# A change to a kernel

A Trainium2 kernel in raw Bass. Each change is traced through the code before it is run; then its result is given, and at the end why.

## The inputs

From the reference program:

~~~python
kernel_name = 'mk_flamingo_gated_d1_seqx_r4_434a43'
~~~

The reference program's inputs, by name, type and shape:

~~~text
x: float32 [2, 1024, 256]
ctx_1024: float32 [2, 64, 256]
mask_1x1xSxS2_fk1: float32 [1, 1, 1024, 64]
g_xattn: float32 [1]
g_ffn: float32 [1]
L0_xattn_Wq: float32 [256, 256]
L0_xattn_bq: float32 [256]
L0_xattn_Wk: float32 [256, 256]
L0_xattn_bk: float32 [256]
L0_xattn_Wv: float32 [256, 256]
L0_xattn_bv: float32 [256]
L0_xattn_Wo: float32 [256, 256]
L0_xattn_bo: float32 [256]
L0_ffn_W_fc: float32 [1024, 256]
L0_ffn_b_fc: float32 [1024]
L0_ffn_A_fc: float32 [16, 256]
L0_ffn_B_fc: float32 [1024, 16]
L0_ffn_W_proj: float32 [256, 1024]
L0_ffn_b_proj: float32 [256]
L0_ffn_A_proj: float32 [16, 1024]
L0_ffn_B_proj: float32 [256, 16]
~~~

## The kernel

This version passes the check below. Parts that the changes do not touch are left out, as marked.

~~~python
from contextlib import ExitStack
import concourse.bass as bass
from concourse import mybir
F32 = mybir.dt.float32
F32R = mybir.dt.float32r
BF16 = mybir.dt.bfloat16
ALU = mybir.AluOpType
ACT = mybir.ActivationFunctionType
AX_X = mybir.AxisListType.X
ABSMAX = bass.bass_isa.ReduceOp.absmax
P = 128
NEG = -1000000000.0
EPS = 1e-5
QMAX = 127.0
ROUNDER = 1.5 * 2.0**23
LORA_SCALING = 2.0
HIDDEN_SLOTS = 4
SHIFT_SLOTS = 4
LAG = 3
T2_FIRST = 5
EARLY = 2
V_BLOCKS_AT = 5
EXP_AND_LN = "natural_log_exp_and_others"
def before_loop():
    return ([("biasT", 0), ("ctxT", 1), ("kT", 2)] + [(("xT", k), 4 + k) for k in range(2)] + [("v", 4)]
            + [(("q", m), 6 + m) for m in range(2)])
def weight_products():
    names = ("wfcT0", "wfcT1", "bfcT0", "bfcT1", "aT", "bprojT")
    return [(name, 6 + n % 2) for n, name in enumerate(names)]
def round_products(first, last):
    order = []
    if not first:
        order.append(("t2", 3))
    for u in range(8):
        order.append((("scores", u), u % 2))
        if u >= LAG:
            order.append((("shiftT", u - LAG), 2 + (u - LAG) % 2))
    order += [(("o", 0), 4), (("den", 0), 5)]
    order += [(("shiftT", u), 2 + u % 2) for u in range(8 - LAG, 8)]
    order += [(("o", 1), 4), (("den", 1), 5)]
    order += weight_products() if first else [(("down", t), 6 + t % 2) for t in range(4)]
    if not last:
        order += [(("xT", k), k) for k in range(2)]
    order += [(("proj", t), (4, 5, 2, 3)[t]) for t in range(4)]
    if not last:
        order += [(("q", m), m) for m in range(2)]
    order += [(("x2T", k), 4 + k) for k in range(2)] + [("lora1", 2)]
    order += [(("up", f), (6, 7, 0, 1, 4, 5, 6, 7)[f]) for f in range(8)]
    if first:
        order += [("wprojT0", 2), ("wprojT1", 2)]
    return order
def after_loop():
    return [("t2", 3)] + [(("down", t), (6, 7, 4, 5)[t]) for t in range(4)]
def flamingo_block(nc, x, ctx, mask, g_xattn, g_ffn, Wq, bq, Wk, bk, Wv, bv, Wo, bo,
                   W_fc, b_fc, A_fc, B_fc, W_proj, b_proj, A_proj, B_proj, out):
    NB, S, D = x.shape
    KC = ctx.shape[1]
    DH = 16
    H = D // DH
    F = W_fc.shape[0]
    R = A_fc.shape[0]
    KD = D // P
    HH = H // KD
    PAIRS = HH // 2
    HP = P // 2
    QUADS = H // 4
    FC = F // P
    T = 4
    N = T * P
    C = S // N
    CHUNKS = NB * C
    UNITS = KD * T
    SCORE_SCALE = float(DH) ** -0.5
    assert D == 256 and KC == 64 and C == 2 and NB * KC == P and F == 1024 and UNITS == 8 and 4 * DH == HP
    parts, bases, at = {}, {}, [0] * 8
    for name, order, times in (("before", before_loop(), 1), ("first", round_products(True, False), 1),
                               ("body", round_products(False, False), CHUNKS - 2),
                               ("last", round_products(False, True), 1), ("after", after_loop(), 1)):
        uses, place = [0] * 8, {}
        for key, bank in order:
            place[key] = (bank, uses[bank])
            uses[bank] += 1
        parts[name], bases[name] = place, (list(at), uses)
        at = [a + times * n for a, n in zip(at, uses)]
    def bank_of(part, key):
        return parts[part][key][0]
    def prior_uses(part, key, i=0):
        bank, use = parts[part][key]
        base, per_round = bases[part]
        if part == "body":
            return (i - 1) * per_round[bank] + (base[bank] + use)
        return base[bank] + use
    def nth(chunk, per_chunk, k=0):
        return chunk * per_chunk + (k + 1)
    with ExitStack() as stack:
        def sb(name, shape, dt=F32):
            return stack.enter_context(nc.sbuf_tensor(name, shape, dt))
        def sem(name):
            return stack.enter_context(nc.semaphore(name))
        ident = sb("ident", [P, P])
        ident_bf = sb("ident_bf", [P, P], BF16)
        head_rows = sb("head_rows", [P, HH])
        quad_rows = sb("quad_rows", [P, 4])
        pair_ones = sb("pair_ones", [P, 2 * DH])
        epsilon = sb("epsilon", [P, 1])
        minus_half = sb("minus_half", [P, 1])
        wq_sb, wk_sb, wv_sb, wo_sb = (sb(n, [P, KD, D]) for n in ("wq_sb", "wk_sb", "wv_sb", "wo_sb"))
        BIASES = KD + QUADS + FC
        bias_rows, bias_cols = sb("bias_rows", [BIASES, P]), sb("bias_cols", [P, BIASES])
        bq_cols, bk_cols, bfc_cols = bias_cols[:, 0:KD], bias_cols[:, KD:KD + QUADS], bias_cols[:, KD + QUADS:]
        bv_sb, bo_gated, bproj_gated = (sb(n, [P, D]) for n in ("bv_sb", "bo_gated", "bproj_gated"))
        gates, gates_tanh = sb("gates", [P, 2]), sb("gates_tanh", [P, 2])
        mask_neg = sb("mask_neg", [P, S // P, KC])
        ctx_sb = sb("ctx_sb", [P, D])
        ctxT = sb("ctxT", [P, KD, NB, KC])
        ctxT_twice = sb("ctxT_twice", [P, KD, NB, 2, KC])
        kT = sb("kT", [P, QUADS, NB, KC])
        kT_hi, kT_lo = sb("kT_hi", [P, QUADS, NB, KC], F32R), sb("kT_lo", [P, QUADS, NB, KC])
        k_hi, k_lo = (sb(n, [P, NB, QUADS, 4, KC], F32R) for n in ("k_hi", "k_lo"))
        v_twice = sb("v_twice", [P, NB, D])
        wfc_sb, wproj_sb = sb("wfc_sb", [P, FC, D]), sb("wproj_sb", [P, KD, F])
        wfcT = sb("wfcT", [P, KD, F], F32R)
        wprojT = sb("wprojT", [P, FC, D], F32R)
        wmax, wmax_all = sb("wmax", [P, 2]), sb("wmax_all", [P, 2])
        wscale, wscale_inv, lora_gain = sb("wscale", [P, 2]), sb("wscale_inv", [P, 2]), sb("lora_gain", [P, 2])
        ffn_gain = sb("ffn_gain", [P, 1])
        LR = 2 * 2 * 2 * R
        LOW = slice(LR // 2, LR)
        afc_sb = sb("afc_sb", [R, D])
        aT = sb("aT", [P, KD + FC, 2, 2, 2, R], F32R)
        afcT, aprojT = (aT[:, blocks].rearrange("p f g c b r -> p f (g c b r)") for blocks in (slice(0, KD), slice(KD, KD + FC)))
        bfc_lora, bfc_parts = sb("bfc_lora", [P, FC, R]), sb("bfc_parts", [P, FC, 4, 2, R], F32R)
        bfcT = sb("bfcT", [LR, F], F32R)
        aproj_sb = sb("aproj_sb", [R, F])
        bproj_lora, bproj_parts = sb("bproj_lora", [P, KD, R]), sb("bproj_parts", [P, KD, 4, 2, R], F32R)
        bprojT = sb("bprojT", [LR, D], F32R)
        x_sb = sb("x_sb", [P, T, D])
        x2 = sb("x2", [P, T, D])
        out_sb = sb("out_sb", [P, T, D])
        stats, moments = sb("stats", [P, 2, T, 6]), sb("moments", [P, 2, T, 2])
        var_eps, rstd = sb("var_eps", [P, 2, T]), sb("rstd", [P, 2, T])
        normed = sb("normed", [P, 2, T, D])
        xnT = sb("xnT", [P, KD, N])
        qT = sb("qT", [P, QUADS, N], F32R)
        v_blocks = sb("v_blocks", [P, H // 2, 2, DH])
        shifted = sb("shifted", [P, SHIFT_SLOTS, HH, KC])
        row_max = sb("row_max", [P, SHIFT_SLOTS, HH])
        probsT = sb("probsT", [P, KD, PAIRS, N])
        den_ln = sb("den_ln", [P, N])
        wfc_room = wfc_sb[:].rearrange("p f d -> p (f d)").rearrange("p (k n) -> p k n", n=N)
        oT, den_guess, den_fix = wfc_room[:, 0:KD], wfc_room[:, KD], wfc_room[:, KD + 1]
        x2T_hi, x2T_lo = sb("x2T_hi", [P, KD, N], F32R), sb("x2T_lo", [P, KD, N], F32R)
        t1, t2 = sb("t1", [LR, N], F32R), sb("t2", [LR, N], F32R)
        hidden = sb("hidden", [P, HIDDEN_SLOTS, N])
        wfc_int = hidden[:].rearrange("p s n -> p (s n)").bitcast(BF16)[:, 0:FC * D].rearrange("p (f d) -> p f d", d=D)
        wproj_int = probsT[:, 1].rearrange("p j n -> p (j n)").bitcast(BF16)[:, 0:KD * F]\
            .rearrange("p (k f) -> p k f", f=F)
        h_hi, h_lo = sb("h_hi", [P, FC, N], F32R), sb("h_lo", [P, FC, N], F32R)
        ps = stack.enter_context(nc.psum_tensor("ps", [P, 8, 512], F32))
        bank_full = [sem(f"bank_full{k}") for k in range(8)]
        bank_free = [sem(f"bank_free{k}") for k in range(8)]
        ctx_loaded, k_loaded, v_loaded = sem("ctx_loaded"), sem("k_loaded"), sem("v_loaded")
        q_loaded, wo_loaded = sem("q_loaded"), sem("wo_loaded")
        bias_loaded, rows_loaded, mask_loaded = sem("bias_loaded"), sem("rows_loaded"), sem("mask_loaded")
        gates_loaded, wfc_loaded, wproj_loaded = sem("gates_loaded"), sem("wfc_loaded"), sem("wproj_loaded")
        lora_loaded, x_loaded, stored = sem("lora_loaded"), sem("x_loaded"), sem("stored")
        idents_zeroed, consts_ready, pair_ones_ready = sem("idents_zeroed"), sem("consts_ready"), sem("pair_ones_ready")
        bias_ready, ctxT_ready, ctxT_twice_ready = sem("bias_ready"), sem("ctxT_ready"), sem("ctxT_twice_ready")
        gates_ready, biases_gated = sem("gates_ready"), sem("biases_gated")
        kT_ready, kT_split, k_hi_ready, k_lo_ready = sem("kT_ready"), sem("kT_split"), sem("k_hi_ready"), sem("k_lo_ready")
        vector_step, pool_step = sem("vector_step"), sem("pool_step")
        wmax_ready, wmax_reduced, wscale_ready = sem("wmax_ready"), sem("wmax_reduced"), sem("wscale_ready")
        weights_rounded, weights_clipped, wint_ready = sem("weights_rounded"), sem("weights_clipped"), sem("wint_ready")
        lora_gain_ready, lora_prepared = sem("lora_gain_ready"), sem("lora_prepared")
        v_blocks_ready = sem("v_blocks_ready")
        stats_ready, moments_ready, var_eps_ready, rstd_ready, normed_ready = (
            [sem(f"{name}{n}") for n in range(2)] for name in
            ("stats_ready", "moments_ready", "var_eps_ready", "rstd_ready", "normed_ready"))
        stats_waited = sem("stats_waited")
        qhi_ready, qT_ready = sem("qhi_ready"), sem("qT_ready")
        max_ready, shifted_ready = sem("max_ready"), sem("shifted_ready")
        den_ln_ready, den_guessed, oT_ready = sem("den_ln_ready"), sem("den_guessed"), sem("oT_ready")
        x_bo_ready, x2_b_ready = sem("x_bo_ready"), sem("x2_b_ready")
        x2hi_ready, t1hi_ready = sem("x2hi_ready"), sem("t1hi_ready")
        hidden_ready, h_hi_ready, h_split = sem("hidden_ready"), sem("h_hi_ready"), sem("h_split")
        t2hi_ready = sem("t2hi_ready")
        def wait_full(engine, part, key, i=0):
            engine.wait_ge(bank_full[bank_of(part, key)], prior_uses(part, key, i) + 1)
        def wait_read(engine, part, key, i=0):
            engine.wait_ge(bank_free[bank_of(part, key)], prior_uses(part, key, i) + 1)
        def bank(part, key):
            return ps[:, bank_of(part, key)]
        def freed(part, key):
            return bank_free[bank_of(part, key)]
# ... lines 195 to 198 left out
        def _(sp):
# ... lines 200 to 216 left out
            def store(j):
                part = "body" if j + 1 < CHUNKS - 1 else "last" if j + 1 < CHUNKS else "after"
                for t in range(T):
                    wait_read(sp, part, ("down", t), j + 1)
                    sp.dma_start(out_tiles[j * T + t], out_sb[:, t]).then_inc(stored, 16)
            for j in range(1, CHUNKS):
# ... lines 223 to 230 left out
        def _(pool):
            steps = [0]
            def step(instruction):
                steps[0] += 1
                instruction.then_inc(pool_step, 1)
                pool.wait_ge(pool_step, steps[0])
# ... lines 237 to 252 left out
            def inverse_deviation(j, n):
                pool.wait_ge(moments_ready[n], nth(j, 1))
                nc.gpsimd.tensor_tensor(var_eps[:, n], moments[:, n, :, 1],
                                        epsilon[:].broadcast_to([P, T]), ALU.add).then_inc(var_eps_ready[n], 1)
                pool.wait_ge(var_eps_ready[n], nth(j, 1))
                nc.gpsimd.tensor_tensor(rstd[:, n], var_eps[:, n],
                                        minus_half[:].broadcast_to([P, T]), ALU.pow).then_inc(rstd_ready[n], 1)
            def add_gated_bias(dst, src, bias, ready, tiles=range(T)):
                for t in tiles:
                    last = nc.gpsimd.tensor_tensor(dst[:, t], src[:, t], bias[:], ALU.add)
                    if t == T - 1:
                        last.then_inc(ready, 1)
            def keys_low(e):
                nc.gpsimd.tensor_tensor(k_lo[:, e], kT_lo[:, :, e].unsqueeze(2).broadcast_to([P, QUADS, 4, KC]),
                                        quad_rows[:].unsqueeze(1).unsqueeze(3).broadcast_to([P, QUADS, 4, KC]),
                                        ALU.mult).then_inc(k_lo_ready, 1)
            def largest_weight(n):
                pool.wait_ge(wmax_ready, n + 1)
                nc.gpsimd.partition_all_reduce(wmax_all[:, n:n + 1], wmax[:, n:n + 1], P, ABSMAX)\
                    .then_inc(wmax_reduced, 1)
            def round_weights(n):
                flat = (wfc_sb, wproj_sb)[n][:].rearrange("p a d -> p (a d)")
                pool.wait_ge(wscale_ready, n + 1)
                nc.gpsimd.tensor_scalar(flat, flat, wscale_inv[:, n:n + 1], ROUNDER, ALU.mult, ALU.add)\
                    .then_inc(weights_rounded, 1)
            def prepare_lora():
                pool.wait_ge(lora_loaded, 16 * 4)
                pool.wait_ge(lora_gain_ready, 1)
                nc.gpsimd.tensor_scalar(afc_sb[:], afc_sb[:], lora_gain[0:R, 0:1], 0.0, ALU.mult, ALU.add)
                bproj_copies = bproj_lora[:].unsqueeze(2).broadcast_to([P, KD, 4, R])
                bfc_copies = bfc_lora[:].unsqueeze(2).broadcast_to([P, FC, 4, R])
                nc.gpsimd.tensor_scalar(bproj_parts[:, :, :, 0], bproj_copies, 1.0, 0.0, ALU.mult, ALU.add)
                step(nc.gpsimd.tensor_scalar(bfc_parts[:, :, :, 0], bfc_copies, 1.0, 0.0, ALU.mult, ALU.add))
                nc.gpsimd.tensor_tensor(bproj_parts[:, :, :, 1], bproj_copies, bproj_parts[:, :, :, 0].bitcast(F32),
                                        ALU.subtract)
                nc.gpsimd.tensor_tensor(bfc_parts[:, :, :, 1], bfc_copies, bfc_parts[:, :, :, 0].bitcast(F32),
                                        ALU.subtract).then_inc(lora_prepared, 1)
# ... lines 290 to 295 left out
            def take_round(part, i):
                def shift(u):
                    slot = u % SHIFT_SLOTS
                    pool.wait_ge(max_ready, nth(i, UNITS, u))
                    nc.gpsimd.tensor_tensor(shifted[:, slot], shifted[:, slot],
                                            row_max[:, slot].unsqueeze(2).broadcast_to([P, HH, KC]), ALU.subtract)\
                        .then_inc(shifted_ready, 1)
# ... lines 303 to 325 left out
                for f in range(FC):
                    key = ("up", f)
                    pool.wait_ge(hidden_ready, nth(i, FC, f))
                    pool.sem_inc(freed(part, key), 1)
# ... lines 330 to 335 left out
            with pool.Fori(1, CHUNKS - 1) as i:
                take_round("body", i)
            take_round("last", CHUNKS - 1)
        @block.scalar
        def _(act):
# ... lines 341 to 355 left out
            act.sem_inc(freed("before", "biasT"), 1)
# ... lines 357 to 362 left out
            def normed_transposed(part, i):
                for k in range(KD):
                    key = ("xT", k)
                    wait_full(act, part, key, i)
                    nc.scalar.activation(xnT[:, k], bank(part, key), ACT.Copy).then_inc(freed(part, key), 1)
            def queries_high(part, i):
                for g in range(QUADS):
                    m, row = g // 2, g % 2 * HP
                    key = ("q", m)
                    if g % 2 == 0:
                        wait_full(act, part, key, i)
                    nc.scalar.activation(qT[0:HP, g], bank(part, key)[row:row + HP], ACT.Identity,
                                         bias=bq_cols[row:row + HP, m:m + 1]).then_inc(qhi_ready, 1)
# ... lines 376 to 381 left out
            act.sem_inc(freed("before", "ctxT"), 1)
# ... lines 383 to 385 left out
            def t2_high(part, i):
                wait_full(act, part, "t2", i)
                nc.scalar.activation(t2[:], bank(part, "t2")[0:LR], ACT.Copy).then_inc(t2hi_ready, 1)
            def take_round(part, i):
                def exponentials(u):
                    m, t = u // T, u % T
                    key = ("shiftT", u)
                    wait_full(act, part, key, i)
                    nc.scalar.activation(probsT[:, m, :, t * P:(t + 1) * P],
                                         bank(part, key).rearrange("p (j n) -> p j n", j=PAIRS), ACT.Exp)\
                        .then_inc(freed(part, key), 1)
                def guess_inverse(m):
                    key = ("den", m)
                    wait_full(act, part, key, i)
                    nc.scalar.activation(den_ln[:], bank(part, key), ACT.Ln).then_inc(den_ln_ready, 1)
                    act.wait_ge(den_ln_ready, nth(i, KD, m))
                    if m == 1:
                        act.wait_ge(oT_ready, nth(i, KD, 0))
                    nc.scalar.activation(den_guess, den_ln[:], ACT.Exp, scale=-1.0).then_inc(den_guessed, 1)
                def unround_weights(n):
                    act.wait_ge(weights_clipped, n + 1)
                    nc.scalar.activation((wfc_int, wproj_int)[n], (wfc_sb, wproj_sb)[n][:], ACT.Copy, bias=-ROUNDER)\
                        .then_inc(wint_ready, 1)
# ... lines 409 to 445 left out
                for f in range(FC):
                    key = ("up", f)
                    wait_full(act, part, key, i)
                    act.wait_ge(h_split, nth(i, FC, f))
# ... lines 450 to 462 left out
            with act.Fori(1, CHUNKS - 1) as i:
                take_round("body", i)
            take_round("last", CHUNKS - 1)
            t2_high("after", 0)
        @block.vector
        def _(dve):
            steps = [0]
            def step(instruction):
                steps[0] += 1
                instruction.then_inc(vector_step, 1)
                dve.wait_ge(vector_step, steps[0])
            def layernorm_stats(n, src, t):
                instruction = nc.vector.bn_stats(stats[:, n, t], src[:, t])
                if t == T - 1:
                    instruction.then_inc(stats_ready[n], 1)
            def layernorm_moments(n, j):
                dve.wait_ge(stats_ready[n], nth(j, 1))
                dve.sem_inc(stats_waited, 1)
                for t in range(T):
                    last = nc.vector.bn_aggr(moments[:, n, t], stats[:, n, t])
                last.then_inc(moments_ready[n], 1)
            def layernorm_apply(n, src, j):
                dve.wait_ge(moments_ready[n], nth(j, 1))
                dve.wait_ge(rstd_ready[n], nth(j, 1))
                for t in range(T):
                    nc.vector.tensor_scalar(normed[:, n, t], src[:, t], moments[:, n, t, 0:1], rstd[:, n, t:t + 1],
                                            ALU.subtract, ALU.mult).then_inc(normed_ready[n], 1)
            def queries_low(part, i, j, quads=range(QUADS)):
                for g in quads:
                    m, row = g // 2, g % 2 * HP
                    key = ("q", m)
                    dve.wait_ge(qhi_ready, nth(j, QUADS, g))
                    nc.vector.scalar_tensor_tensor(qT[HP:P, g], bank(part, key)[row:row + HP],
                                                   bq_cols[row:row + HP, m:m + 1], qT[0:HP, g].bitcast(F32),
                                                   ALU.add, ALU.subtract).then_inc(qT_ready, 1)
                    if g % 2:
                        dve.wait_ge(qT_ready, nth(j, QUADS, g))
                        dve.sem_inc(freed(part, key), 1)
# ... lines 501 to 514 left out
            dve.sem_inc(freed("before", "kT"), 1)
            dve.wait_ge(consts_ready, 1)
            def keys_high(e):
                nc.vector.tensor_tensor(k_hi[:, e],
                                        kT_hi[:, :, e].bitcast(F32).unsqueeze(2).broadcast_to([P, QUADS, 4, KC]),
                                        quad_rows[:].unsqueeze(1).unsqueeze(3).broadcast_to([P, QUADS, 4, KC]),
                                        ALU.mult).then_inc(k_hi_ready, 1)
            def largest_weights(n):
                dve.wait_ge((wfc_loaded, wproj_loaded)[n], 16)
                nc.vector.tensor_reduce(wmax[:, n:n + 1], (wfc_sb, wproj_sb)[n][:].rearrange("p a d -> p (a d)"), AX_X,
                                        ALU.max, apply_absolute_value=True).then_inc(wmax_ready, 1)
            def weight_scale(n):
                dve.wait_ge(wmax_reduced, n + 1)
                step(nc.vector.tensor_scalar(wscale[:, n:n + 1], wmax_all[:, n:n + 1], 1.0 / QMAX, None, ALU.mult))
                nc.vector.reciprocal(wscale_inv[:, n:n + 1], wscale[:, n:n + 1]).then_inc(wscale_ready, 1)
                dve.wait_ge(wscale_ready, n + 1)
                nc.vector.tensor_scalar(lora_gain[:, n:n + 1], wscale_inv[:, n:n + 1], LORA_SCALING, None, ALU.mult)\
                    .then_inc(lora_gain_ready, 1)
            keys_high(0)
            largest_weights(0)
            dve.wait_ge(mask_loaded, 16)
            step(nc.vector.tensor_scalar(mask_neg[:], mask_neg[:], NEG, None, ALU.mult))
            dve.wait_ge(rows_loaded, 16 * 3)
            dve.wait_ge(gates_ready, 1)
            nc.vector.tensor_scalar(bo_gated[:], bo_gated[:], gates_tanh[:, 0:1], None, ALU.mult)
            nc.vector.tensor_scalar(bproj_gated[:], bproj_gated[:], gates_tanh[:, 1:2], None, ALU.mult)\
                .then_inc(biases_gated, 1)
            queries_low("before", 0, 0, (0, 1))
            weight_scale(0)
            def read_a(part):
                wait_full(dve, part, "aT")
                src = bank(part, "aT")[:, 0:(KD + FC) * R].rearrange("p (f r) -> p f r", r=R)\
                    .unsqueeze(2).broadcast_to([P, KD + FC, 2, R])
                nc.vector.tensor_copy(aT[:, :, 0, 0], src)
                step(nc.vector.tensor_copy(aT[:, :, 1, 0], src))
                nc.vector.tensor_tensor(aT[:, :, 0, 1], src, aT[:, :, 0, 0].bitcast(F32), ALU.subtract)
                nc.vector.tensor_tensor(aT[:, :, 1, 1], src, aT[:, :, 1, 0].bitcast(F32), ALU.subtract)\
                    .then_inc(freed(part, "aT"), 1)
            def clip_weights(n):
                flat = (wfc_sb, wproj_sb)[n][:].rearrange("p a d -> p (a d)")
                dve.wait_ge(weights_rounded, n + 1)
                nc.vector.tensor_scalar(flat, flat, ROUNDER + QMAX, ROUNDER - QMAX - 1, ALU.min, ALU.max)\
                    .then_inc(weights_clipped, 1)
            def t2_low(part, j, i):
                dve.wait_ge(t2hi_ready, nth(j, 1))
                nc.vector.tensor_tensor(t2[LOW], bank(part, "t2")[LOW], t2[LOW].bitcast(F32), ALU.subtract)\
                    .then_inc(freed(part, "t2"), 1)
            def gated_ffn(part, j, t, i):
                key = ("down", t)
                dve.wait_ge(x2_b_ready, nth(j, 1))
                wait_full(dve, part, key, i)
                nc.vector.scalar_tensor_tensor(out_sb[:, t], bank(part, key)[:, 0:D], ffn_gain[:, 0:1],
                                               out_sb[:, t], ALU.mult, ALU.add).then_inc(freed(part, key), 1)
            def take_round(part, i):
                entry, chunk_of_entry = (i // C, i % C) if isinstance(i, int) else (dve.snap(i // C), dve.snap(i % C))
                def mask_scores(u):
                    slot = u % SHIFT_SLOTS
                    key = ("scores", u)
                    wait_full(dve, part, key, i)
                    if u >= SHIFT_SLOTS:
                        wait_full(dve, part, ("shiftT", u - SHIFT_SLOTS), i)
                    nc.vector.tensor_tensor(
                        shifted[:, slot], bank(part, key).rearrange("p (h k) -> p h k", h=HH),
                        mask_neg[:, chunk_of_entry * T + u % T].unsqueeze(1).broadcast_to([P, HH, KC]), ALU.add)\
                        .then_inc(freed(part, key), 1)
                def row_maxima(u):
                    slot = u % SHIFT_SLOTS
                    wait_read(dve, part, ("scores", u), i)
                    nc.vector.tensor_reduce(row_max[:, slot], shifted[:, slot], AX_X, ALU.max).then_inc(max_ready, 1)
                def normalise(m):
                    dve.wait_ge(den_guessed, nth(i, KD, m))
                    nc.vector.tensor_tensor(den_fix, bank(part, ("den", m)), den_guess, ALU.mult)\
                        .then_inc(freed(part, ("den", m)), 1)
                    wait_full(dve, part, ("o", m), i)
                    nc.vector.scalar_tensor_tensor(oT[:, m], bank(part, ("o", m)), -1.0, den_guess,
                                                   ALU.mult, ALU.mult).then_inc(freed(part, ("o", m)), 1)
                    wait_read(dve, part, ("den", m), i)
                    wait_read(dve, part, ("o", m), i)
                    nc.vector.scalar_tensor_tensor(oT[:, m], den_fix, 2.0, oT[:, m],
                                                   ALU.subtract, ALU.mult).then_inc(oT_ready, 1)
                def gated_attention():
                    dve.wait_ge(x_bo_ready, nth(i, 1))
                    for t in range(T):
                        key = ("proj", t)
                        wait_full(dve, part, key, i)
                        nc.vector.scalar_tensor_tensor(x2[:, t], bank(part, key)[:, 0:D], gates_tanh[:, 0:1],
                                                       x2[:, t], ALU.mult, ALU.add).then_inc(freed(part, key), 1)
                        if t:
                            wait_read(dve, part, ("proj", t - 1), i)
                            layernorm_stats(1, x2, t - 1)
                    wait_read(dve, part, ("proj", T - 1), i)
                    layernorm_stats(1, x2, T - 1)
                def split_normed_low():
                    for k in range(KD):
                        key = ("x2T", k)
                        dve.wait_ge(x2hi_ready, nth(i, KD, k))
                        nc.vector.tensor_tensor(x2T_lo[:, k], bank(part, key), x2T_hi[:, k].bitcast(F32),
                                                ALU.subtract).then_inc(freed(part, key), 1)
                def split_lora1():
                    key = "lora1"
                    dve.wait_ge(t1hi_ready, nth(i, 1))
                    nc.vector.tensor_tensor(t1[LOW], bank(part, key)[LOW], t1[LOW].bitcast(F32), ALU.subtract)\
                        .then_inc(freed(part, key), 1)
                def split_hidden_low():
                    for f in range(FC):
                        dve.wait_ge(h_hi_ready, nth(i, FC, f))
                        nc.vector.tensor_tensor(h_lo[:, f], hidden[:, f % HIDDEN_SLOTS],
                                                h_hi[:, f].bitcast(F32), ALU.subtract).then_inc(h_split, 1)
                def place_values():
                    v_pairs = v_twice[:, entry, :].rearrange("p (j i d) -> p j i d", i=2, d=DH)
                    nc.vector.tensor_copy(v_blocks[0:KC, :, 0], v_pairs[0:KC, :, 0])
                    nc.vector.tensor_copy(v_blocks[KC:P, :, 1], v_pairs[KC:P, :, 1]).then_inc(v_blocks_ready, 1)
                mask_scores(0)
                for u in range(UNITS):
                    if u + 1 < UNITS:
                        mask_scores(u + 1)
                    row_maxima(u)
                    if part != "first" and u == V_BLOCKS_AT:
                        place_values()
                    if part == "first":
                        if u == 0:
                            clip_weights(0)
                        if u == 1:
                            queries_low("before", 0, 0, (2, 3))
                    else:
                        if u == 1:
                            t2_low(part, i - 1, i)
                        if u == 5:
                            gated_ffn(part, i - 1, 0, i)
                if part == "first":
                    wait_full(dve, "before", "v")
                    nc.vector.tensor_tensor(v_twice[:], bank("before", "v").rearrange("p (b d) -> p b d", b=NB),
                                            bv_sb[:].unsqueeze(1).broadcast_to([P, NB, D]), ALU.add)\
                        .then_inc(freed("before", "v"), 1)
                    wait_read(dve, "before", "v")
                    place_values()
                normalise(0)
                if part != "last":
                    dve.wait_ge(x_loaded, 16 * i + 32)
                    for t in range(T):
                        layernorm_stats(0, x_sb, t)
                    layernorm_moments(0, i + 1)
                if part == "first":
                    largest_weights(1)
                if part != "first":
                    gated_ffn(part, i - 1, 1, i)
                if part != "last":
                    layernorm_apply(0, x_sb, i + 1)
                normalise(1)
                if part == "first":
                    weight_scale(1)
                    nc.vector.tensor_scalar(ffn_gain[:], wscale[:, 1:2], gates_tanh[:, 1:2], None, ALU.mult)
                    keys_high(1)
                else:
                    gated_ffn(part, i - 1, 2, i)
                if part == "body":
                    gated_ffn(part, i - 1, 3, i)
                gated_attention()
                layernorm_moments(1, i)
                if part == "first":
                    clip_weights(1)
                if part == "last":
                    gated_ffn(part, i - 1, 3, i)
                if part != "last":
                    queries_low(part, i, i + 1, (0,))
                layernorm_apply(1, x2, i)
                if part == "first":
                    read_a(part)
                if part != "last":
                    queries_low(part, i, i + 1, (1, 2, 3))
                split_normed_low()
                split_lora1()
                split_hidden_low()
            take_round("first", 0)
            with dve.Fori(1, CHUNKS - 1) as i:
                take_round("body", i)
            take_round("last", CHUNKS - 1)
            t2_low("after", CHUNKS - 1, 0)
            for t in range(T):
                gated_ffn("after", CHUNKS - 1, t, 0)
        @block.tensor
        def _(pe):
            def claim(part, key, i=0):
                prior = prior_uses(part, key, i)
                if not isinstance(prior, int) or prior > 0:
                    pe.wait_ge(bank_free[bank_of(part, key)], prior)
                return bank(part, key)
            def done(instruction, part, key):
                instruction.then_inc(bank_full[bank_of(part, key)], 1)
            def transpose_normed(part, i, name, n, j):
                dst = [claim(part, (name, k), i) for k in range(KD)]
                for t in range(T):
                    pe.wait_ge(normed_ready[n], nth(j, T, t))
                    for k in range(KD):
                        last = nc.tensor.transpose(dst[k][:, t * P:(t + 1) * P],
                                                   normed[:, n, t, k * P:(k + 1) * P], ident[:])
                        if t == T - 1:
                            done(last, part, (name, k))
            def queries(part, i):
                for k in range(KD):
                    wait_read(pe, part, ("xT", k), i)
                for m in range(KD):
                    dst = claim(part, ("q", m), i)
                    for k in range(KD):
                        last = nc.tensor.matmul(dst, wq_sb[:, k, m * P:(m + 1) * P], xnT[:, k],
                                                start=(k == 0), stop=(k == KD - 1))
                    done(last, part, ("q", m))
            pe.wait_ge(consts_ready, 1)
            pe.wait_ge(ctx_loaded, 16)
            dst = claim("before", "ctxT")
            for k in range(KD):
                last = nc.tensor.transpose(dst[:, k * P:(k + 1) * P], ctx_sb[:, k * P:(k + 1) * P], ident[:])
            done(last, "before", "ctxT")
            pe.wait_ge(k_loaded, 16)
            pe.wait_ge(ctxT_ready, 1)
            dst = claim("before", "kT")
            for g in range(QUADS):
                for n in range(2):
                    for k in range(KD):
                        last = nc.tensor.matmul(dst[n * HP:(n + 1) * HP, g * P:(g + 1) * P],
                                                wk_sb[:, k, g * HP:(g + 1) * HP],
                                                ctxT[:, k].rearrange("p b n -> p (b n)"),
                                                start=(k == 0), stop=(k == KD - 1))
            done(last, "before", "kT")
            pe.wait_ge(bias_loaded, 16 * 4)
            done(nc.tensor.transpose(claim("before", "biasT")[:, 0:BIASES], bias_rows[:], ident[0:BIASES, 0:BIASES]),
                 "before", "biasT")
            transpose_normed("before", 0, "xT", 0, 0)
            pe.wait_ge(q_loaded, 16)
            queries("before", 0)
            pe.wait_ge(k_hi_ready, 1)
            pe.wait_ge(k_lo_ready, 1)
            pe.wait_ge(pair_ones_ready, 1)
            def values():
                pe.wait_ge(v_loaded, 16)
                pe.wait_ge(ctxT_twice_ready, 1)
                dst = claim("before", "v")
                for e in range(NB):
                    for k in range(KD):
                        last = nc.tensor.matmul(dst[:, e * D:(e + 1) * D],
                                                ctxT_twice[:, k, e].rearrange("p a n -> p (a n)"), wv_sb[:, k],
                                                start=(k == 0), stop=(k == KD - 1))
                done(last, "before", "v")
            def transpose_wfc(part):
                pe.wait_ge(wint_ready, 1)
                for k in range(KD):
                    dst = claim(part, f"wfcT{k}").bitcast(BF16)
                    for f in range(FC):
                        last = nc.tensor.transpose(dst[:, f * P:(f + 1) * P], wfc_int[:, f, k * P:(k + 1) * P],
                                                   ident_bf[:])
                    done(last, part, f"wfcT{k}")
            def transpose_bfc(part):
                pe.wait_ge(lora_prepared, 1)
                for n in range(2):
                    dst = claim(part, f"bfcT{n}")
                    for c in range(4):
                        last = nc.tensor.transpose(dst[0:LR, c * P:(c + 1) * P],
                                                   bfc_parts[:, n * 4 + c].rearrange("p q b r -> p (q b r)").bitcast(F32),
                                                   ident[:])
                    done(last, part, f"bfcT{n}")
            def transpose_wproj(part, n):
                pe.wait_ge(wint_ready, 2)
                dst = claim(part, f"wprojT{n}").bitcast(BF16)
                for c in range(FC // 2):
                    f = n * FC // 2 + c
                    for k in range(KD):
                        last = nc.tensor.transpose(dst[:, c * D + k * P:c * D + (k + 1) * P],
                                                   wproj_int[:, k, f * P:(f + 1) * P], ident_bf[:])
                done(last, part, f"wprojT{n}")
            def transpose_a_and_bproj(part):
                pe.wait_ge(lora_prepared, 2)
                dst = claim(part, "aT")
                for n, (a, blocks) in enumerate(((afc_sb, KD), (aproj_sb, FC))):
                    for f in range(blocks):
                        column = (n * KD + f) * R
                        last = nc.tensor.transpose(dst[:, column:column + R], a[:, f * P:(f + 1) * P], ident[0:R, 0:R])
                done(last, part, "aT")
                dst = claim(part, "bprojT")
                for k in range(KD):
                    last = nc.tensor.transpose(dst[0:LR, k * P:(k + 1) * P],
                                               bproj_parts[:, k].rearrange("p q b r -> p (q b r)").bitcast(F32),
                                               ident[:])
                done(last, part, "bprojT")
            def lora2(part, i, blocks):
                dst = claim(part, "t2", i) if blocks[0] == 0 else bank(part, "t2")
                for f in blocks:
                    pe.wait_ge(h_split, nth(i - 1, FC, f + HIDDEN_SLOTS))
                    for n, h in enumerate((h_hi, h_lo)):
                        last = nc.tensor.matmul(dst[0:LR], aprojT[:, f], h[:, f],
                                                start=(f == 0 and n == 0), stop=(f == FC - 1 and n == 1))
                if blocks[-1] == FC - 1:
                    done(last, part, "t2")
            def down(part, t, i, blocks=range(FC), finish=True):
                dst = claim(part, ("down", t), i) if blocks[0] == 0 else bank(part, ("down", t))
                tile = slice(t * P, (t + 1) * P)
                for f in blocks:
                    for n, h in enumerate((h_hi, h_lo)):
                        nc.tensor.matmul(dst[:, 0:D], h[:, f, tile], wprojT[:, f],
                                         start=(f == 0 and n == 0), stop=False)
                if blocks[-1] == FC - 1 and finish:
                    finish_down(part, t, i)
            def finish_down(part, t, i):
                wait_read(pe, part, "t2", i)
                done(nc.tensor.matmul(bank(part, ("down", t))[:, 0:D], t2[:, t * P:(t + 1) * P], bprojT[:],
                                      start=False, stop=True), part, ("down", t))
            def take_round(part, i):
                entry = i // C if isinstance(i, int) else pe.snap(i // C)
                def scores(u):
                    m, t = u // T, u % T
                    if t == 0:
                        pe.wait_ge(qT_ready, nth(i, QUADS, 2 * m + 1))
                    dst = claim(part, ("scores", u), i)
                    for g in (2 * m, 2 * m + 1):
                        for n, keys in enumerate((k_hi, k_lo)):
                            last = nc.tensor.matmul(dst[:, g % 2 * 256:g % 2 * 256 + 256],
                                                    qT[:, g, t * P:(t + 1) * P],
                                                    keys[:, entry, g].rearrange("p h k -> p (h k)"),
                                                    start=(n == 0), stop=(n == 1))
                    done(last, part, ("scores", u))
                def transpose_shifted(u):
                    pe.wait_ge(shifted_ready, nth(i, UNITS, u))
                    dst = claim(part, ("shiftT", u), i)
                    for j in range(PAIRS):
                        last = nc.tensor.transpose(dst[:, j * P:(j + 1) * P],
                                                   shifted[:, u % SHIFT_SLOTS, 2 * j:2 * j + 2]
                                                   .rearrange("p h k -> p (h k)"), ident[:])
                    done(last, part, ("shiftT", u))
                def weighted_values(m):
                    wait_read(pe, part, ("shiftT", m * T + T - 1), i)
                    dst = claim(part, ("den", m), i)
                    for j in range(PAIRS):
                        last = nc.tensor.matmul(dst[32 * j:32 * j + 32], pair_ones[:], probsT[:, m, j],
                                                start=True, stop=True)
                    done(last, part, ("den", m))
                    pe.wait_ge(v_blocks_ready, nth(i, 1))
                    dst = claim(part, ("o", m), i)
                    for j in range(PAIRS):
                        last = nc.tensor.matmul(dst[32 * j:32 * j + 32],
                                                v_blocks[:, m * PAIRS + j].rearrange("p i d -> p (i d)"),
                                                probsT[:, m, j], start=True, stop=True)
                    done(last, part, ("o", m))
                def project():
                    pe.wait_ge(oT_ready, nth(i, KD, 1))
                    for t in range(T):
                        dst = claim(part, ("proj", t), i)
                        for m in range(KD):
                            last = nc.tensor.matmul(dst[:, 0:D], oT[:, m, t * P:(t + 1) * P], wo_sb[:, m],
                                                    start=(m == 0), stop=(m == KD - 1))
                        done(last, part, ("proj", t))
                def lora1():
                    if part == "first":
                        wait_read(pe, part, "aT")
                    dst = claim(part, "lora1", i)
                    for v in (x2T_hi, x2T_lo):
                        for k in range(KD):
                            if v is x2T_lo:
                                wait_read(pe, part, ("x2T", k), i)
                            last = nc.tensor.matmul(dst[0:LR], afcT[:, k], v[:, k],
                                                    start=(k == 0 and v is x2T_hi),
                                                    stop=(k == KD - 1 and v is x2T_lo))
                    done(last, part, "lora1")
                def up_high(f):
                    dst = claim(part, ("up", f), i)
                    for k in range(KD):
                        pe.wait_ge(x2hi_ready, nth(i, KD, k))
                        nc.tensor.matmul(dst, wfcT[:, k, f * P:(f + 1) * P], x2T_hi[:, k], start=(k == 0), stop=False)
                def up_low(f):
                    for k in range(KD):
                        nc.tensor.matmul(bank(part, ("up", f)), wfcT[:, k, f * P:(f + 1) * P], x2T_lo[:, k],
                                         start=False, stop=False)
                def up_lora(f):
                    wait_read(pe, part, "lora1", i)
                    done(nc.tensor.matmul(bank(part, ("up", f)), bfcT[:, f * P:(f + 1) * P], t1[:],
                                          start=False, stop=True), part, ("up", f))
                for u in range(UNITS):
                    if part != "first" and u in (2, 3):
                        wait_read(pe, "first", "wprojT1")
                        down(part, 0, i, (range(FC // 2), range(FC // 2, FC))[u - 2], finish=False)
                    scores(u)
                    if u >= LAG:
                        transpose_shifted(u - LAG)
                    if part == "first":
                        if u == UNITS - 1:
                            values()
                    else:
                        if u < 2:
                            lora2(part, i, (range(T2_FIRST), range(T2_FIRST, FC))[u])
                        if u == 4:
                            finish_down(part, 0, i)
                weighted_values(0)
                for u in range(UNITS - LAG, UNITS):
                    transpose_shifted(u)
                    if part != "first" and u >= UNITS - 2:
                        down(part, 1, i, (range(FC // 2), range(FC // 2, FC))[u - (UNITS - 2)])
                weighted_values(1)
                if part == "first":
                    transpose_wfc(part)
                    transpose_bfc(part)
                    pe.wait_ge(wo_loaded, 16)
                else:
                    down(part, 2, i)
                    if part == "body":
                        down(part, 3, i)
                if part != "last":
                    transpose_normed(part, i, "xT", 0, i + 1)
                project()
                if part != "last":
                    queries(part, i)
                else:
                    down(part, 3, i)
                if part == "first":
                    transpose_a_and_bproj(part)
                    pe.wait_ge(k_hi_ready, NB)
                    pe.wait_ge(k_lo_ready, NB)
                transpose_normed(part, i, "x2T", 1, i)
                for f in range(EARLY):
                    up_high(f)
                lora1()
                for f in range(EARLY):
                    up_low(f)
                for f in range(EARLY, FC):
                    up_high(f)
                    up_low(f)
                    up_lora(f - EARLY)
                    if part == "first" and f in (4, 6):
                        transpose_wproj(part, f // 2 - 2)
                for f in range(FC - EARLY, FC):
                    up_lora(f)
            take_round("first", 0)
            with pe.Fori(1, CHUNKS - 1) as i:
                take_round("body", i)
            take_round("last", CHUNKS - 1)
            lora2("after", CHUNKS, range(FC))
            for t in range(T):
                down("after", t, 0)
_INS = ["x", "ctx_1024", "mask_1x1xSxS2_fk1", "g_xattn", "g_ffn",
        "L0_xattn_Wq", "L0_xattn_bq", "L0_xattn_Wk", "L0_xattn_bk", "L0_xattn_Wv", "L0_xattn_bv",
        "L0_xattn_Wo", "L0_xattn_bo", "L0_ffn_W_fc", "L0_ffn_b_fc", "L0_ffn_A_fc", "L0_ffn_B_fc",
        "L0_ffn_W_proj", "L0_ffn_b_proj", "L0_ffn_A_proj", "L0_ffn_B_proj"]
def kernel(**inputs):
    import numpy as np
    import concourse.bacc as bacc
    from concourse.bass_utils import run_bass_kernel_spmd
    nc = bacc.Bacc("TRN2", target_bir_lowering=False, num_devices=1)
    arrays, args = {}, []
    for name in _INS:
        a = np.ascontiguousarray(inputs[name])
        arrays[f"in_{name}"] = a
        args.append(nc.dram_tensor(f"in_{name}", a.shape, mybir.dt.from_np(a.dtype), kind="ExternalInput").ap())
    shape = arrays["in_x"].shape
    out = nc.dram_tensor("out_0", shape, F32, kind="ExternalOutput").ap()
    flamingo_block(nc, *args, out)
    r = run_bass_kernel_spmd(nc, [arrays], core_ids=[0])
    return r.results[0]["out_0"]
~~~

## The check

Each version is built for the chip and then run in the instruction-level simulator with its race detector on. The run must end, and the outputs must be finite and agree with the reference within bounds. A version can fail by a data race, a semaphore race, a deadlock, NaN or inf, wrong values, a read of memory that it has not written, or a refusal by the build. The simulator fills memory that was never written with NaN and refuses most reads of bytes that still belong to an earlier tile.

## Change 1, to the kernel above

~~~diff
--- before.py
+++ after.py
@@ -17,7 +17,7 @@
 HIDDEN_SLOTS = 4
 SHIFT_SLOTS = 4
 LAG = 3
-T2_FIRST = 5
+T2_FIRST = 4
 EARLY = 2
 V_BLOCKS_AT = 5
 EXP_AND_LN = "natural_log_exp_and_others"
@@ -45,7 +45,7 @@
     if not last:
         order += [(("q", m), m) for m in range(2)]
     order += [(("x2T", k), 4 + k) for k in range(2)] + [("lora1", 2)]
-    order += [(("up", f), (6, 7, 0, 1, 4, 5, 6, 7)[f]) for f in range(8)]
+    order += [(("up", f), (6, 3, 7, 0, 1, 4, 5, 6)[f]) for f in range(8)]
     if first:
         order += [("wprojT0", 2), ("wprojT1", 2)]
     return order
@@ -914,19 +914,21 @@
                 else:
                     down(part, 2, i)
                     if part == "body":
-                        down(part, 3, i)
+                        down(part, 3, i, range(FC // 2))
                 if part != "last":
                     transpose_normed(part, i, "xT", 0, i + 1)
                 project()
                 if part != "last":
                     queries(part, i)
                 else:
-                    down(part, 3, i)
+                    down(part, 3, i, range(FC // 2))
                 if part == "first":
                     transpose_a_and_bproj(part)
                     pe.wait_ge(k_hi_ready, NB)
                     pe.wait_ge(k_lo_ready, NB)
                 transpose_normed(part, i, "x2T", 1, i)
+                if part != "first":
+                    down(part, 3, i, range(FC // 2, FC))
                 for f in range(EARLY):
                     up_high(f)
                 lora1()
~~~

### Trace

1. The diff, hunk by hunk.
   - `T2_FIRST` 5 → 4: `lora2` in a non-first round takes blocks 0–3 at u=0 and 4–7 at u=1. It touches bank 3 (`t2`) and `h_split`.
   - The `up` banks become f0:6, f1:3, f2:7, f3:0, f4:1, f5:4, f6:5, f7:6, in every round's use tables.
   - `down(part, 3, …)` in body and last is cut into blocks 0–3 at the old place and blocks 4–7 after `transpose_normed(part, i, "x2T", 1, i)`. It touches bank 7, since `6 + t % 2` is 7 for t=3.

2. `T2_FIRST`. Does any block wait for something new? The wait is `nth(i - 1, FC, f + HIDDEN_SLOTS)`. At i=1 it is 5..8 for u=0 and 9..12 for u=1, so only the cut moves. The DVE adds 8 per round; the extra 4 that 12 calls for would come from lines left out, and they are not guessed at. The final value needed is 12 for either cut. `start` and `stop` hold for f=0 and f=7, and `done` falls after f=7. DVE reaches `t2_low` at u=1, after `mask_scores(2)`. That needs scores(2), which PE issues after both `lora2` halves and the first half of `down(0)`; neither needs `t2_low`. Nothing new here.

3. The `up` banks in the first round. Bank 3's listed order there is shiftT odd tiles, proj 3, up 1, and PE issues them in that order. `up_high(1)` claims bank 3 after proj 3 is freed by `gated_attention`, which precedes `layernorm_apply(1, …)` and so the x2T transposes. Next round's `t2` is first in bank 3's list, and its claim counts up 1's release by `pool.sem_inc(freed(part, key), 1)`. Bank 6 holds f0 and f7: `up_high(7)` needs f0 released, and `up_lora(0)` was issued at f=2.

4. Did the old bank 7 claim of up 1 guard the weights? `up_high(0)` reads both halves of `wfcT`, and wfcT1 lies on bank 7. PE has already passed `claim(part, "bprojT")`, which needs wfcT1 and bfcT1 freed on bank 7. That claim closes the question for `wfcT`. `bprojT` is covered by up 2's claim on bank 7, long before `finish_down`.

5. The split of down 3. Its matmuls for f=0..3 issue no `done`: `blocks[-1] == FC - 1` is false for `range(4)`. The second half takes `bank(...)` and calls `finish_down`, which increments `bank_full[7]`. That increment now comes after the x2T transposes. Who waits for it, and where?

6. DVE in body: after `gated_ffn(part, i - 1, 2, i)` it runs `if part == "body": gated_ffn(part, i - 1, 3, i)`, and only then `gated_attention()`, `layernorm_moments(1, i)` and `layernorm_apply(1, x2, i)`. `gated_ffn` starts with `wait_full(dve, part, key, i)` on down 3.
   Counts for bank 7: before has q1, giving 1; first has wfcT1, bfcT1, bprojT and up 2, giving 5. Body uses are down 1 (0), down 3 (1) and up 2 (2). At i=1 the wait is for 5+1+1 = 7. Increments reached are 5 plus down 1, so 6. Only down 3 can supply the seventh.

7. PE at i=1: `down(2)`, the first half of `down(3)`, xT transposes, `project()`, `queries`, then `transpose_normed(…, "x2T", 1, i)`. Its claim of x2T 0 is on bank 4. Uses there: before xT0 and v, 2; first o0, o1, proj 0, x2T 0, up 5, reaching 7. In body x2T 0 follows o0, o1, proj 0, so the claim waits for `bank_free[4]` ≥ 10. DVE's `normalise` releases o0 and o1, reaching 9. The tenth is proj 0's, released inside `gated_attention`. Even past the claims, `pe.wait_ge(normed_ready[1], nth(j, T, t))` needs `layernorm_apply(1, …)`.

8. Does another engine break the circle? The printed release of proj 0 is DVE's own, and `normed_ready[1]` for this round comes from DVE. PE is one program stream: it cannot reach the second half of down 3 while its wait is unmet. DVE cannot pass `wait_full` for 7. The cycle closes on every schedule.

9. The last round, for completeness: DVE runs `gated_ffn(part, i - 1, 3, i)` before `layernorm_apply(1, x2, i)`, while PE now wants that round's `normed` first. The same circle would appear there. Parts of `take_round` on Pool and ACT are left out; they do not enter it.

10. Weighing: the bank renumbering and the `lora2` cut trace clean, and no race is seen in the first round. The certain fault comes in the first body trip: DVE waits for down 3's completion, PE waits for DVE's release of proj 0. The forecast is that the kernel stops there for ever, with CHUNKS = 4 making that body trip certain to run.

Verdict before the run: it deadlocks (chance of passing: 2 in 100).

### Result

The version deadlocked.

~~~text
DeadlockException: Deadlock detected!
simulate(): machine quiescent with 9 timeline(s) still parked — deadlock:
  Core 0: PL waits for DVE, DVE waits for PE, PE waits for PL.
  The program has branches, so an instruction said to be still to come may never run.
  Core 0: PL is stuck at I-261 (TensorTensor, kernel.py:255): moments_ready1 (Sem156) is 1 and must be >= 2. DVE I-1122 (BNStatsAggregate, kernel.py:482) would add 1, but comes 16 instructions after I-1093, where DVE is stuck; 1 more instruction would add to it.
  Core 0: DVE is stuck at I-1093 (TensorScalarPtr, kernel.py:566): bank_full7 (Sem107) is 6 and must be >= 7. PE I-1978 (Matmult, kernel.py:818) adds 1 on each pass of its loop, and PE is stuck in that loop at I-2085; 6 more instructions would add to it.
  Core 0: PE is stuck at I-2085 (EventSemaphore, just before kernel.py:709): bank_free4 (Sem112) is 9 and must be >= 10. PL I-287 (EventSemaphore, just before kernel.py:330) would add 1, but comes 17 instructions after I-261, where PL is stuck; 10 more instructions would add to it.
  Core 0: SP is stuck at I-81 (DMACopy, kernel.py:221): bank_free7 (Sem115) is 6 and must be >= 7. PL I-278 (EventSemaphore, just before kernel.py:330) would add 1, but comes 11 instructions after I-261, where PL is stuck; 6 more instr
~~~

## Trying a fix

Steps 5 to 8 found this fault: DVE at I-1093 has `bank_full7` 6 of 7, PE at I-2085 has `bank_free4` 9 of 10, PL awaits `moments_ready1`. Step 9 names the last-round twin. Both `gated_ffn` calls for down 3 must follow `layernorm_apply(1, x2, i)`, which preserves the PE split.

~~~diff
--- before.py
+++ after.py
@@ -668,12 +668,8 @@
                 else:
                     gated_ffn(part, i - 1, 2, i)
-                if part == "body":
-                    gated_ffn(part, i - 1, 3, i)
                 gated_attention()
                 layernorm_moments(1, i)
                 if part == "first":
                     clip_weights(1)
-                if part == "last":
-                    gated_ffn(part, i - 1, 3, i)
                 if part != "last":
                     queries_low(part, i, i + 1, (0,))
@@ -681,4 +677,6 @@
                 if part == "first":
                     read_a(part)
+                else:
+                    gated_ffn(part, i - 1, 3, i)
                 if part != "last":
                     queries_low(part, i, i + 1, (1, 2, 3))
~~~

DVE now supplies the proj 0 release and all of `normed` before it waits for down 3, so PE reaches the second half; up 2 claims bank 7 only after that release. The counts stay as they were. The risk is the left-out Pool code that refills `out_sb`: it likely waits for the stores, and the message shows Pool reaching `inverse_deviation` with tile 3 unstored, so no new circle is expected. A pass is likely. Chance of passing: 84 in 100.

The patched version passed the check.

The run confirms that both circles are gone; the version was not run on a chip. The patch cures the fault and keeps the PE split. "must follow" is too strong: the second half could instead precede the x2T transposes on PE. On DVE, down 3's release now stands behind `layernorm_apply(1, x2, i)`, and its store waits for that release. In body, `queries_low(part, i, i + 1, (1, 2, 3))` still stands behind the `gated_ffn` call for down 3, but not behind the store. The Pool wait for stores was a guess.

## Why change 1 failed

The rule comes from the code: each stream issues in order, so two streams are stuck when each needs an increment that stands behind the other's unmet wait. Before the change all of down 3 preceded `project()` in body, and in the last round it still preceded the x2T transposes. A chip would hang too; the Trainium skill's page on debugging hangs lists unsatisfiable semaphore waits as a usual cause.

The trace in hindsight. The forecast was right, and steps 6 to 8 decided it. One sentence of step 6 is false in a detail: `gated_ffn` starts with `dve.wait_ge(x2_b_ready, nth(j, 1))`, and `wait_full` comes second; the message shows DVE held by the second, so the forecast is untouched.

Step 2 left the extra 4 of `h_split` to unprinted lines; the run's first body trip got past those waits. Step 9 says of the unprinted Pool and ACT parts that "they do not enter it". The message prints PL in its cycle, because its edge from PE to PL names a later release, for an `up` bank. By the code the release PE lacks is DVE's for proj 0, so the two-engine circle stands.

Step 9's circle in the last round was not reached by the failing run. There PE would pass the claim and stop at `normed_ready`; the patched version lacks it, since its single call covers both parts.

To carry over. When a producer's finishing part is moved later on one engine, find each consumer's wait on the other engine and check that nothing the producer now waits for before that part stands behind that wait, directly or through a third engine, in each part of the program where the two occur; here these are the body and the last round.
